# A change to a kernel

A Trainium2 kernel in raw Bass. Each change is traced through the code before it is run; then its result is given, and at the end why.

## The inputs

From the reference program:

~~~python
kernel_name = 'mk_early_fusion_d1_tok_img768_r4_80e11c'
~~~

The reference program's inputs, by name, type and shape:

~~~text
x: float32 [64, 3, 224, 224]
txt: float32 [64, 77, 192]
L0_tok_weight: float32 [191, 769]
L0_tok_bias: float32 [191]
L0_attn_w_qkv: float32 [192, 576]
L0_attn_b_qkv: float32 [576]
L0_attn_scale: float32 [12]
L0_attn_w_proj: float32 [192, 192]
L0_attn_b_proj: float32 [192]
L0_ffn_w1: float32 [192, 96]
L0_ffn_b1: float32 [96]
L0_ffn_w2: float32 [96, 8]
L0_ffn_b2: float32 [8]
L0_ffn_down_w: float32 [8, 192, 256]
L0_ffn_down_b: float32 [8, 256]
L0_ffn_up_w: float32 [8, 256, 192]
L0_ffn_gamma: float32 [192]
L0_ffn_beta: float32 [192]
~~~

## The kernel

This version passes the check below. Parts that the changes do not touch are left out, as marked.

~~~python
from contextlib import ExitStack
import concourse.bass as bass
from concourse import mybir
ALU = mybir.AluOpType
ACT = mybir.ActivationFunctionType
AX = mybir.AxisListType
F32 = mybir.dt.float32
BF16 = mybir.dt.bfloat16
F32R = mybir.dt.float32r
LN_EPS = 1e-5
GATE_EPS = 1e-8
MASK = -1e30
# ... lines 13 to 15 left out
THIRD = 64
PAIRS = [(0, 1), (2, 0), (1, 2)]
STARTS = [0, 2 * THIRD, THIRD]
RIGHT = [0, 1, 2, 0, 1]
NL = len(RIGHT)
# ... lines 21 to 23 left out
def thirds(pair):
    u, v = pair
    if v == u + 1:
        return [(slice(0, 128), slice(u * THIRD, (v + 1) * THIRD))]
    return [(slice(k * THIRD, (k + 1) * THIRD), slice(w * THIRD, (w + 1) * THIRD)) for k, w in enumerate(pair)]
def stack_parts(raw_w, top, stack):
# ... lines 30 to 35 stand in the diff
    ident_bf = ctx.enter_context(nc.sbuf_tensor("ident_bf", [96, 96], BF16))
    neg_diag = ctx.enter_context(nc.sbuf_tensor("neg_diag", [96, 2, 96], BF16))
    zeroed = ctx.enter_context(nc.semaphore("c_zeroed"))
# ... lines 39 to 42 left out
    with nc.Block() as block:
        @block.gpsimd
        def _(pool):
# ... lines 46 to 48 left out
            for n, (view, size, fill) in enumerate(((ident[:], 128, 1.0), (ident_bf[:], 96, 1.0),
                                                    (neg_diag[:, 0, :], 96, MASK), (neg_diag[:, 1, :], 96, MASK))):
                nc.gpsimd.affine_select(out=view, in_=view, compare_op=ALU.not_equal, fill=fill, base=0,
                                        pattern=[[-1, size]], channel_multiplier=1).then_inc(first, 1)
# ... lines 53 to 55 left out
def tokenize(nc, ctx, sems, sb_const, x, tok_w, tok_bias, tokens):
# ... lines 57 to 60 left out
    R = IMG * NP
    G = B // IMG
    ROW = P16 * HW
    E = tok_w.shape[1] + 1
# ... lines 65 to 68 left out
    def sb(name, shape, dt=F32):
        return ctx.enter_context(nc.sbuf_tensor(name, shape, dt))
# ... lines 71 to 85 left out
    turned = [ctx.enter_context(nc.psum_tensor(f"t_turned{n}", [128, BANK], F32)) for n in range(4)]
# ... lines 87 to 99 left out
    stored = [sem(f"t_stored{p}") for p in range(2)]
    zt_done = sem("t_zt_done")
    out_rows = tokens.rearrange("b (hp wp) e -> (b hp) (wp e)", wp=NP)
    with nc.Block() as block:
# ... lines 104 to 122 left out
        def _(pe):
            pe.wait_ge(weights_in, 48)
            pe.wait_ge(sb_const["ident_ready"], 1)
            def turn(g, p, w, first):
                n = g * NP + w
                pe.wait_ge(gathered, n + 1)
                for half in range(2):
                    bank = turned[2 * (w % 2) + half]
# ... lines 131 to 160 left out
        def _(dve):
# ... lines 162 to 170 left out
            def group(g, p, first, last):
                for w in range(NP + 1):
# ... lines 173 to 177 left out
                    if w < NP:
# ... lines 179 to 187 left out
                        nc.vector.scalar_tensor_tensor(time_bias[w % 2][:], w_time[:], tnew[p][:, w:w + 1],
                                                       bias_bc[:], ALU.mult, ALU.add).then_inc(tb_done, 1)
                    if w > 0:
                        if w == 1 and not first:
                            dve.wait_ge(stored[p], 8 * g - 8 * p)
                        dve.wait_ge(prod_ready, n)
                        dve.wait_ge(tb_done, n)
                        nc.vector.tensor_tensor(tok[p][:, w - 1, 1:E], prod[(w - 1) % 2][0:R, 0:E - 1],
                                                time_bias[(w - 1) % 2][:], ALU.add).then_inc(z_done, 1)
# ... lines 197 to 206 left out
        def _(act):
# ... lines 208 to 213 left out
            def time_features(g, p):
                act.wait_ge(sq_done, (g + 1) * NP)
                nc.scalar.activation(tnew[p][:], ssq[p][:], ACT.Sqrt, bias=1.0).then_inc(tnew_ready, 1)
# ... lines 217 to 223 left out
            def group(g, p, first, last):
# ... lines 225 to 242 left out
                nc.scalar.activation(tok[p][:, :, 0], ssz[p][:], ACT.Sqrt, bias=1.0).then_inc(zt_done, 1)
                act.wait_ge(zt_done, g + 1)
                rows = out_rows[bass.ds(g * R, R)]
                act.dma_start(rows, tok[p][:].rearrange("r w e -> r (w e)")).then_inc(stored[p], 16)
# ... lines 247 to 257 left out
            for p in range(2):
                act.wait_ge(stored[p], 8 * G)
def attend(nc, ctx, sems, sb_const, tokens, txt, w_qk, b_qk, w_v, b_v, scale, w_proj, b_proj, mixed):
    NI, NT, E = mixed.shape
    IMG_T = tokens.shape[1]
    H = scale.shape[0]
    D = E // H
    T = 3
    TP = 96
    LAST = NT - (T - 1) * TP
    PAD = T * TP
# ... lines 269 to 280 left out
    def sb(name, shape, dt=F32):
        return ctx.enter_context(nc.sbuf_tensor(name, shape, dt))
# ... lines 283 to 287 left out
    w_top = sb("a_w_top", [128, 3, 3 * E])
# ... lines 289 to 300 left out
    mv = sb("a_mv", [96, T, 2])
    veps = sb("a_veps", [96, T])
    rstd = sb("a_rstd", [96, T])
# ... lines 304 to 321 left out
    st = ctx.enter_context(nc.psum_tensor("a_st", [128, T, BANK], F32))
# ... lines 323 to 329 left out
    pool_own = sem("a_pool_own")
# ... lines 331 to 353 left out
    stored = [sem(f"a_stored{r}") for r in range(3)]
# ... lines 355 to 365 left out
    class Step:
# ... lines 367 to 392 left out
        def bank(self, unit):
# ... lines 394 to 404 left out
    def wait(eng, semaphore, value):
        if not (isinstance(value, int) and value <= 0):
            eng.wait_ge(semaphore, value)
    N_WEIGHTS = 13
    with nc.Block() as block:
        @block.sync
        def _(sp):
            def dma(out, in_, semaphore, **kw):
                sp.dma_start(out, in_, **kw).then_inc(semaphore, 16)
# ... lines 414 to 423 left out
            def load_tokens(dst, n, semaphore):
                img = tokens[bass.ds(n, 1)].rearrange("a t e -> (a t) e")
                dma(dst[:, 0:2, :], img[0:2 * TP].rearrange("(t p) e -> p t e", p=TP), semaphore)
                dma(dst[0:IMG_T - 2 * TP, 2, :], img[2 * TP:IMG_T], semaphore)
                dma(dst[IMG_T - 2 * TP:LAST, 2, :], txt[bass.ds(n, 1)].rearrange("a t e -> (a t) e"), semaphore)
# ... lines 429 to 433 left out
            def step(st_):
                if st_.next is not None:
                    n, k, r = st_.next
                    wait(sp, hn_ready, T * (n - 2))
                    load_tokens(h_front[r], n, hf_in[r])
                if st_.next_finish is not None:
                    n, k, r = st_.next_finish
                    wait(sp, h2_done, 2 * (n - 2))
# ... lines 442 to 444 left out
                if st_.front is not None:
                    n, k, r = st_.front
                    wait(sp, st_ready, H * (n - 2))
# ... lines 448 to 470 left out
            for r in range(3):
                sp.wait_ge(stored[r], 32 * len(range(r, NI, 3)))
        @block.gpsimd
        def _(pool):
            nc.gpsimd.memset(minus_half[:], -0.5)
            for r in range(3):
                nc.gpsimd.memset(v_st[r][:], 0.0).then_inc(pool_own, 1)
            for r in range(3):
                pool.wait_ge(pool_own, 3)
                nc.gpsimd.memset(v_st[r][:, :, :, D:D + 1], 1.0).then_inc(pool_own, 1)
            for r in range(3):
                pool.wait_ge(pool_own, 6)
# ... lines 483 to 485 left out
                last.then_inc(pool_own, 1)
            pool.wait_ge(pool_own, 9)
            pool.nop().then_inc(cleared, 1)
            OWN = 9
            def normalise(image, st_):
                n, k, r = image
                pool.wait_ge(stats, 2 * T * (n + 1))
                settled(pool, sb_const)
                nc.gpsimd.tensor_scalar(veps[:], mv[:, :, 1], LN_EPS, None, ALU.add).then_inc(pool_own, 1)
                pool.wait_ge(pool_own, OWN + 2 * n + 1)
                nc.gpsimd.tensor_tensor(rstd[:], veps[:], minus_half[:], ALU.pow).then_inc(pool_own, 1)
                pool.wait_ge(pool_own, OWN + 2 * n + 2)
                if st_ is not None:
                    pool.wait_ge(work_ready, st_.seq("t1") + 1)
                settled(pool, sb_const)
                for t in range(T):
                    for o, size in ((E, THIRD), (0, E)):
                        last = nc.gpsimd.tensor_scalar(hn[:, t, o:o + size], h_front[r][:, t, 0:size], mv[:, t, 0:1],
                                                       rstd[:, t:t + 1], ALU.subtract, ALU.mult)
                    last.then_inc(hn_ready, 1)
# ... lines 506 to 516 left out
            def step(st_):
                if st_.finish is not None:
                    n, k, r = st_.finish
                    pool.wait_ge(hr_in[r], 48 * (k + 1))
                    nc.gpsimd.tensor_tensor(h_res[r][:], h_res[r][:], bp_bc[:], ALU.add).then_inc(res_ready, 1)
# ... lines 522 to 531 left out
                if st_.front is not None:
                    pool.wait_ge(split, 4 * st_.front[0] + 3)
                    nc.gpsimd.tensor_tensor(parts[:, 2], qk_rest[:], parts[:, 1], ALU.subtract).then_inc(split, 1)
# ... lines 535 to 540 left out
        def _(pe):
            def unit(name, st_):
# ... lines 543 to 545 left out
                wait(pe, work_free[st_.bank(name)], st_.turns(name))
                if name in NEEDS:
                    made_from = NEEDS[name]
                    pe.wait_ge(work_free[st_.bank(made_from)], st_.turns(made_from) + 1)
# ... lines 550 to 605 left out
            def step(st_):
                for h in range(H):
                    if st_.core is not None:
                        n, k, r = st_.core
                        wait(pe, exp_done, H * n + h)
# ... lines 611 to 614 left out
                    if st_.maxima is not None:
# ... lines 616 to 618 left out
                        wait(pe, max_done, H * n + h)
# ... lines 620 to 626 left out
        def _(act):
            def unit(name, st_):
# ... lines 629 to 633 left out
                if kind == "x":
                    ins = nc.scalar.copy(oT[:, j, 0:NT], wb[:, 0:NT])
                elif kind == "t":
                    n = st_.front[0]
                    if j == 0:
                        wait(act, hn_low_third, n)
                        wait(act, hn_low, n)
# ... lines 641 to 644 left out
                    act.sem_inc(work_free[st_.bank(name)], 1)
                    return
                elif kind == "q":
                    wait(act, split, 4 * st_.front[0])
                    ins = nc.scalar.activation(qk[:, j, :], wb[0:96, 0:NT], ACT.Identity, bias=bqk_s[:, j:j + 1],
                                               scale=scl[:, j:j + 1] if j < 2 else 1.0)
                elif kind == "n":
                    ins = nc.scalar.activation(onT[:, j, :], wb[0:96, 0:PAD], ACT.Identity, bias=bv[:, j:j + 1])
                else:
                    t0, nt = ((0, 2), (2, 1))[j]
                    dst = v_st[st_.front[2]][:, t0:t0 + nt, :, 0:D]
                    ins = nc.scalar.copy(dst, wb[0:96, 0:nt * E].rearrange("p (t h d) -> p t h d", t=nt, d=D))
                ins.then_inc(work_free[st_.bank(name)], 1)
# ... lines 658 to 675 left out
            nc.scalar.copy(bqk_s[:, 2:4], bqk[:, 2:4]).then_inc(sb_const["bias_scaled"], 1)
            for m in range(2):
                nc.scalar.activation(bqk_s[:, m:m + 1], bqk[:, m:m + 1], ACT.Identity,
                                     scale=scl[:, m:m + 1]).then_inc(sb_const["bias_scaled"], 1)
# ... lines 680 to 686 left out
        def _(dve):
# ... lines 688 to 702 left out
            def statistics(image):
                n, k, r = image
                dve.wait_ge(hf_in[r], 48 * (k + 1))
                wait(dve, hn_ready, T * n)
# ... lines 707 to 710 left out
                for t in range(T):
                    nc.vector.bn_aggr(mv[:, t, :], bst[:, t, :]).then_inc(stats, 1)
            def unit(name, st_):
# ... lines 714 to 718 left out
                if kind == "m":
# ... lines 720 to 726 left out
                    nc.vector.scalar_tensor_tensor(m_lo[j][:], wb[0:H // 2, 0:PAD], -1.0, m_hi[j][:],
                                                   ALU.mult, ALU.subtract).then_inc(m_ready[j], 1)
# ... lines 729 to 738 left out
                else:
                    n, k, r = st_.finish
                    if j == 0:
                        dve.wait_ge(res_ready, n + 1)
                        wait(dve, stored[r], 32 * k)
                    t0, nt = ((0, 2), (2, 1))[j]
                    ins = nc.vector.tensor_tensor(h_out[r][:, t0:t0 + nt, :].rearrange("p t e -> p (t e)"),
                                                  wb[0:96, 0:nt * E],
                                                  h_res[r][:, t0:t0 + nt, :].rearrange("p t e -> p (t e)"), ALU.add)
                    ins.then_inc(h2_done, 1)
                    dve.wait_ge(h2_done, 2 * n + j + 1)
                    dve.sem_inc(free, 1)
            def split_part(i, st_):
                n, k, r = st_.front
                if i == 0:
                    for q in ("q2", "q3"):
                        dve.wait_ge(work_free[st_.bank(q)], st_.turns(q) + 1)
# ... lines 756 to 760 left out
                if i == 0:
                    ins = nc.vector.tensor_copy(parts[:, 0], qk[:])
                elif i == 1:
                    ins = nc.vector.tensor_tensor(qk_rest[:], qk[:], parts[:, 0], ALU.subtract)
                else:
                    ins = nc.vector.tensor_copy(parts[:, 1], qk_rest[:])
                ins.then_inc(split, 1)
            def take_parts(image):
                n = image[0]
                dve.wait_ge(hn_turned, 2 * n + 2)
                wait(dve, hn_high, n)
                wait(dve, hn_low, n)
                wait(dve, hn_low_third, n)
                high_bits(nc.vector, hn_top[:], hnT[:]).then_inc(hn_top_ready, 1)
                dve.wait_ge(hn_top_ready, n + 1)
                rows, pair = slice(THIRD, 128), slice(PAD, 2 * PAD)
                nc.vector.tensor_tensor(hn_st[rows, 1, :], hnT[rows, pair], hn_top[rows, pair], ALU.subtract
                                        ).then_inc(hn_low_third, 1)
            def step(st_):
                for h in range(H):
# ... lines 781 to 792 left out
                    if st_.next is not None and h == 3:
                        statistics(st_.next)
# ... lines 795 to 797 left out
            nc.vector.memset(w_st[THIRD:128, NL - 1, :].bitcast(F32), 0.0).then_inc(w_top_ready, 1)
            high_bits(nc.vector, w_top[:], raw_qkv[:]).then_inc(w_top_ready, 1)
            dve.wait_ge(w_top_ready, 2)
            for o, whole, part in stack_parts(raw_qkv[:], w_top[:], w_st[:])[1]:
                last = nc.vector.tensor_tensor(o, whole, part, ALU.subtract)
            last.then_inc(w_parts, 1)
            steps(dve, step)
def mix_experts(nc, ctx, sems, sb_const, mixed, w1, b1, w2, b2, down_w, down_b, up_w, gamma, beta, out):
    NE, E, DH = down_w.shape
    RH = w1.shape[1]
    TP, T = 112, 4
    N = TP * T
    src = mixed.rearrange("b t e -> (b t) e")
    dst = out.rearrange("b t e -> (b t) e")
    NTILE = src.shape[0] // N
    M2 = DH // 128
    TOP_K = 2
    assert src.shape[0] == NTILE * N and NTILE >= 7 and E == 192 and RH == 96
    ident = sb_const["ident"]
    def sb(name, shape, dt=F32):
        return ctx.enter_context(nc.sbuf_tensor(name, shape, dt))
    def sem(name):
# ... lines 820 to 828 stand in the diff
    up_low = sb("m_up_low", [128, NE, M2, E], F32R)
    down_b_sb = sb("m_downb", [128, NE, M2])
    b1_sb = sb("m_b1", [RH, 1])
    w2_sb = sb("m_w2", [RH, NE])
    b2_bc = sb("m_b2", [TP, T, NE])
    gamma_bc = sb("m_gamma", [TP, 1, E])
    beta_bc = sb("m_beta", [TP, 1, E])
    minus_half = sb("m_mh", [TP, T])
# ... lines 837 to 853 stand in the diff
    ex = sb("m_ex", [TP, T, NE])
    total = sb("m_total", [TP, T])
# ... lines 856 to 867 left out
    z = [sb(f"m_z{a}", [128, M2, N]) for a in range(2)]
    z_top = [sb(f"m_z_top{a}", [128, M2, N]) for a in range(2)]
    z_high = [sb(f"m_zh{a}", [128, M2, N], F32R) for a in range(2)]
    z_low = [sb(f"m_zl{a}", [128, M2, N], F32R) for a in range(2)]
    acc = [sb(f"m_acc{p}", [TP, T, E]) for p in range(2)]
# ... lines 873 to 875 left out
    fb = [ps(f"m_front{n}") for n in range(2)]
# ... lines 877 to 880 left out
    pool_own = sem("m_pool_own")
    xn_ready = sem("m_xn_ready")
    hb_ready = sem("m_hb_ready")
    front_ready = sem("m_front_ready")
    front_free = sem("m_front_free")
# ... lines 886 to 896 left out
    raw_in = [sem(f"m_raw_in_{w}") for w in ("w1", "down", "up")]
# ... lines 898 to 903 left out
    acc_done = sem("m_acc_done")
    fstats = sem("m_fstats")
# ... lines 906 to 912 stand in the diff
            self.first = isinstance(self.s, int) and self.s == 0
            fixed = isinstance(k, int)
            self.next = self._tile(k, p, -1) if not fixed or self.s + 1 < NTILE else None
            self.front = self._tile(k, p, 0) if not fixed or self.s < NTILE else None
            self.experts = self._tile(k, p, 1) if not fixed or 1 <= self.s <= NTILE else None
            self.end = self._tile(k, p, 2) if not fixed or 2 <= self.s <= NTILE + 1 else None
# ... lines 919 to 930 left out
            do(Step(s // 2, s % 2))
    def wait(eng, semaphore, value):
# ... lines 933 to 940 stand in the diff
        which = 0 if i == 0 else 1 if i < UP else 2
        if which == 2:
            raw_w = raw_up[:, i - UP]
            top = w_top[i % 2][:, 0:M2 * E].rearrange("p (a o) -> p a o", a=M2)
# ... lines 945 to 952 stand in the diff
        for i, (k, a, b) in enumerate(pairs):
            last = pe.matmul(o, left[a](k), right[b](k),
                             start=(i == 0), stop=(i == len(pairs) - 1))
        return last
    with nc.Block() as block:
        @block.sync
        def _(sp):
            def dma(o, i, semaphore, **kw):
                sp.dma_start(o, i, **kw).then_inc(semaphore, 16)
            def load(tile):
                n, k, p = tile
# ... lines 964 to 972 stand in the diff
                dma(down_b_sb[:, :, m], down_b[:, m * 128:(m + 1) * 128].rearrange("n p -> p n"), weights_in,
                    allow_slow_non_contiguous=True)
# ... lines 975 to 983 stand in the diff
                dma(raw_up[:, :, m, :], up_w[:, m * 128:(m + 1) * 128, :].rearrange("n p o -> p n o"), raw_in[2])
            def step(st):
                if st.next is not None and not st.first:
                    n, k, p = st.next
                    wait(sp, xn_ready, T * (n - 1))
                    wait(sp, hb_ready, n - 1)
                    load(st.next)
                if st.end is not None:
                    n, k, p = st.end
                    sp.wait_ge(final, FINAL_OPS * (n + 1))
                    rows = dst[bass.ds(n * N, N)].rearrange("(t p) e -> p t e", p=TP)
                    dma(rows, y[p][:], stored[p])
            steps(sp, step)
            for p in range(2):
                sp.wait_ge(stored[p], 16 * len(range(p, NTILE, 2)))
        @block.gpsimd
        def _(pool):
# ... lines 1001 to 1003 left out
            nc.gpsimd.affine_select(out=lower[:], in_=lower[:], compare_op=ALU.is_gt, fill=0.0, base=0,
                                    pattern=[[1, NE], [-1, NE]], channel_multiplier=0).then_inc(lower_ready, 1)
# ... lines 1006 to 1015 stand in the diff
                nc.gpsimd.tensor_tensor(h_beta[p][:], h_in[p][:], beta_bc[:].to_broadcast([TP, T, E]),
                                        ALU.add).then_inc(hb_ready, 1)
            def finish(tile, part):
                n, k, p = tile
# ... lines 1020 to 1040 stand in the diff
                pool.wait_ge(z_top_ready, NE * n + e + 1)
                wait(pool, up_ready, 2 * (NE * n + e - 1))
                nc.gpsimd.tensor_tensor(z_low[e % 2][:, 1, :], z[e % 2][:, 1, :], z_top[e % 2][:, 1, :],
                                        ALU.subtract).then_inc(z_low_rest, 1)
            def step(st):
                for e in range(NE):
                    if st.experts is not None:
                        low_z(e, st)
                    if st.next is not None and e == 3:
                        deviation(st.next)
                    if st.end is not None and e in (1, 3, 4):
                        finish(st.end, (1, 3, 4).index(e))
# ... lines 1053 to 1057 left out
            deviation((0, 0, 0))
            steps(pool, step)
        @block.tensor
# ... lines 1061 to 1076 stand in the diff
                    if isinstance(n, int) and n == 0:
                        pe.wait_ge(zeros, 2)
                        pe.wait_ge(w_high, 1)
                        pe.wait_ge(w_low, 1)
                    last = stacked(bank[0:RH, 0:N], w1_st[:], x_st[p])
                else:
                    for t in range(T):
                        last = pe.matmul(bank[0:TP, t * NE:(t + 1) * NE], uT[:, t * TP:(t + 1) * TP], w2_sb[:],
# ... lines 1085 to 1091 stand in the diff
                n, k, p = st.experts
                if isinstance(n, int) and n == 0:
                    pe.wait_ge(w_high, e + 2)
# ... lines 1095 to 1098 left out
                for m in range(M2):
                    wait(pe, z_ready, M2 * (NE * n + e - 2) + m + 1)
                    stacked(hid[M2 * (e % 2) + m][:, 0:N], down_st[:, e, :, m * 128:(m + 1) * 128], x_st[p]
                            ).then_inc(hid_ready, 1)
            def up(e, tile):
                n, k, p = tile
                if isinstance(n, int) and n == 0:
                    pe.wait_ge(w_high, UP + e + 1)
                    pe.wait_ge(w_low, UP + e + 1)
# ... lines 1108 to 1110 left out
                for j in range(T // 2):
                    wait(pe, acc_done, T * (NE * n + e - 1) + 2 * j + 2)
                    for i in range(2):
                        rows = slice((2 * j + i) * TP, (2 * j + i + 1) * TP)
                        last = three_passes(pe, upb[j][0:TP, i * E:(i + 1) * E],
                                            (lambda m: z_high[e % 2][:, m, rows], lambda m: z_low[e % 2][:, m, rows]),
                                            (lambda m: up_high[:, e, m, :], lambda m: up_low[:, e, m, :]), M2)
                    last.then_inc(up_ready, 1)
            def step(st):
                for e in range(NE):
# ... lines 1121 to 1127 stand in the diff
                    if e > 0 and st.experts is not None:
                        up(e - 1, st.experts)
            pe.wait_ge(weights_in, 16 * N_WEIGHTS)
            steps(pe, step)
        @block.scalar
# ... lines 1133 to 1150 stand in the diff
                for m in range(M2):
                    act.wait_ge(hid_ready, M2 * (NE * n + e) + m + 1)
                    if m == 0:
                        wait(act, z_low_ready, NE * n + e - 1)
                        wait(act, z_low_rest, NE * n + e - 1)
                    nc.scalar.activation(z[e % 2][:, m, :], hid[M2 * (e % 2) + m][:, 0:N], ACT.Gelu,
                                         bias=down_b_sb[:, e, m:m + 1]).then_inc(z_ready, 1)
            def high_z(e, st):
                n, k, p = st.experts
                act.wait_ge(z_top_ready, NE * n + e + 1)
                wait(act, up_ready, 2 * (NE * n + e - 1))
                nc.scalar.copy(z_high[e % 2][:], z_top[e % 2][:]).then_inc(z_high_ready, 1)
# ... lines 1163 to 1171 stand in the diff
                    act.wait_ge(w_top_ready, i + 1)
                    for o, top in high:
                        last = nc.scalar.copy(o, top)
# ... lines 1175 to 1187 stand in the diff
                    if st.experts is not None:
# ... lines 1189 to 1199 stand in the diff
            def statistics(tile):
                n, k, p = tile
                dve.wait_ge(h_loaded[p], 16 * (k + 1))
                wait(dve, xn_ready, T * n)
                for t in range(T):
                    nc.vector.bn_stats(bst[:, t, :], h_in[p][:, t, :]).then_inc(stats, 1)
                dve.wait_ge(stats, 2 * T * n + T)
# ... lines 1207 to 1229 stand in the diff
                dve.wait_ge(acc_done, T * NE * (n + 1))
                for t in range(T):
                    nc.vector.bn_stats(fst[:, t, :], acc[p][:, t, :]).then_inc(fstats, 1)
                dve.wait_ge(fstats, 2 * T * n + T)
                settled(dve, sb_const)
                for t in range(T):
                    nc.vector.bn_aggr(fmv[:, t, :], fst[:, t, :]).then_inc(fstats, 1)
            def gate(tile, part):
                n, k, p = tile
                count = [(0, 3, 7, 11)[part]]
                def chain(ins):
                    count[0] += 1
                    ins.then_inc(gate_step, 1)
                    dve.wait_ge(gate_step, GATE_OPS * n + count[0])
                def wide(tile_, shape=(TP, T, NE)):
                    return tile_[:].unsqueeze(2).to_broadcast(list(shape))
# ... lines 1246 to 1253 stand in the diff
                    chain(nc.vector.tensor_tensor(shifted[:], logits[:], wide(lmax), ALU.subtract))
                elif part == 1:
                    dve.wait_ge(ex_ready, n + 1)
                    chain(nc.vector.tensor_reduce(total[:], ex[:], AX.X, ALU.add))
                    chain(nc.vector.reciprocal(rtotal[:], total[:]))
                    chain(nc.vector.tensor_tensor(routing[:], ex[:], wide(rtotal), ALU.mult))
                    chain(nc.vector.tensor_tensor(above[:], others, own, ALU.is_gt))
                elif part == 2:
                    chain(nc.vector.tensor_tensor(equal[:], others, own, ALU.is_equal))
                    chain(nc.vector.tensor_tensor(tie[:].rearrange("p t e j -> p t (e j)"),
                                                  equal[:].rearrange("p t e j -> p t (e j)"),
                                                  lower[:].rearrange("p e j -> p (e j)").unsqueeze(1)
                                                  .to_broadcast([TP, T, NE * NE]), ALU.mult))
                    chain(nc.vector.tensor_tensor(ahead[:], above[:], tie[:], ALU.add))
                    chain(nc.vector.tensor_reduce(rank[:], ahead[:], AX.X, ALU.add))
                else:
                    chain(nc.vector.scalar_tensor_tensor(sparse[:], rank[:], float(TOP_K), routing[:],
                                                         ALU.is_lt, ALU.mult))
                    chain(nc.vector.tensor_reduce(kept[:], sparse[:], AX.X, ALU.add))
                    chain(nc.vector.tensor_scalar(kept_eps[:], kept[:], GATE_EPS, None, ALU.add))
                    chain(nc.vector.reciprocal(rkept[:], kept_eps[:]))
                    assert count[0] == GATE_OPS
# ... lines 1276 to 1282 stand in the diff
                high_bits(nc.vector, x_top[:], xT[:]).then_inc(x_top_ready, 1)
                dve.wait_ge(x_top_ready, n + 1)
                rows = slice(THIRD, 128)
                nc.vector.tensor_tensor(x_st[p][rows, 1, :], xT[rows, 1, :], x_top[rows, 1, :], ALU.subtract
                                        ).then_inc(x_low_third, 1)
            def split_z(e, st):
                n, k, p = st.experts
                dve.wait_ge(z_ready, M2 * (NE * n + e + 1))
                wait(dve, z_high_ready, NE * n + e - 1)
                wait(dve, z_low_rest, NE * n + e - 1)
                high_bits(nc.vector, z_top[e % 2][:], z[e % 2][:]).then_inc(z_top_ready, 1)
                dve.wait_ge(z_top_ready, NE * n + e + 1)
                wait(dve, up_ready, 2 * (NE * n + e - 1))
                nc.vector.tensor_tensor(z_low[e % 2][:, 0, :], z[e % 2][:, 0, :], z_top[e % 2][:, 0, :],
                                        ALU.subtract).then_inc(z_low_ready, 1)
            def split_weights(first, end):
                for i in range(first, end):
                    which, raw_w, top, _, low = weight_split(i)
                    if i in (0, 1, UP):
                        dve.wait_ge(raw_in[which], 16 * RAW_PARTS[which])
# ... lines 1303 to 1305 left out
                    high_bits(nc.vector, top, raw_w).then_inc(w_top_ready, 1)
                    dve.wait_ge(w_top_ready, i + 1)
                    for o, whole, part in low:
                        last = nc.vector.tensor_tensor(o, whole, part, ALU.subtract)
                    last.then_inc(w_low, 1)
            def sums(e, tile):
# ... lines 1312 to 1318 stand in the diff
                    if e > 0:
                        dve.wait_ge(acc_done, T * (NE * n + e - 1) + t + 1)
                    before = xn[p] if e == 0 else acc[p]
                    nc.vector.scalar_tensor_tensor(acc[p][:, t, :], upb[t // 2][0:TP, (t % 2) * E:(t % 2 + 1) * E],
                                                   gates[p][:, t, e:e + 1], before[:, t, 0:E], ALU.mult, ALU.add
                                                   ).then_inc(acc_done, 1)
            def step(st):
                if st.first:
                    split_weights(0, 1)
# ... lines 1328 to 1334 stand in the diff
                    return
                for e in range(NE):
                    if st.experts is not None:
                        split_z(e, st)
                        if e > 0:
                            sums(e - 1, st.experts)
                    if st.end is not None and e == 0:
                        sums(NE - 1, st.end)
# ... lines 1343 to 1364 stand in the diff
                 w1, b1, w2, b2, down_w, down_b, up_w, gamma, beta, out):
    B, NT, E = out.shape
    tokens = nc.dram_tensor("tokens_scratch", (B, NT - txt.shape[1], E), F32).ap()
    mixed = nc.dram_tensor("mixed_scratch", (B, NT, E), F32).ap()
    with ExitStack() as sems:
# ... lines 1370 to 1372 left out
        with ExitStack() as ctx:
            attend(nc, ctx, sems, sb_const, tokens, txt, w_qk, b_qk, w_v, b_v, scale, w_proj, b_proj, mixed)
        with ExitStack() as ctx:
            mix_experts(nc, ctx, sems, sb_const, mixed, w1, b1, w2, b2, down_w, down_b, up_w, gamma, beta, out)
def by_head_pair(a, E=192, H=12):
# ... lines 1378 to 1389 left out
    E = w_qkv.shape[0]
# ... lines 1391 to 1406 left out
~~~

## The check

Each version is built for the chip and then run in the instruction-level simulator with its race detector on. The run must end, and the outputs must be finite and agree with the reference within bounds. A version can fail by a data race, a semaphore race, a deadlock, NaN or inf, wrong values, a read of memory that it has not written, or a refusal by the build. The simulator fills memory that was never written with NaN and refuses most reads of bytes that still belong to an earlier tile. The race detector takes semaphore waits and drains, with what follows from them, as order. Queue order serves between TensorE's matmuls and transposes, except in the row-tile case below; on another engine it does not order a compute instruction's write after an earlier compute instruction's read, whatever the distance. It also counts as data races, when nothing orders them, two engines on one PSUM bank and 32-partition quadrant, reads included; two matmuls from different row tiles of one tiling mode into one bank and quadrant; and two Pool instructions in which different Q7 cores both read or both write the same 16 partitions, the cores being counted from each operand's start partition. A wait on an engine's compute instruction covers its earlier compute instructions. Most reads of SBUF or PSUM bytes last written under another tensor's name are refused, padding included.

## Change 1, to the kernel above

~~~diff
--- before.py
+++ after.py
@@ -30,6 +30,13 @@
     a, b = slice(0, THIRD), slice(THIRD, 128)
     high = [(stack[b, 1], top[b, 1]), (stack[:, 2], top[:, 2]), (stack[:, 3], top[:, 0]), (stack[a, 4], top[a, 1])]
     low = [(stack[:, 0], raw_w[:, 0], top[:, 0]), (stack[a, 1], raw_w[a, 1], top[a, 1])]
+    return high, low
+MOVING = [0, 0, 1, 2, 2]
+WINDOWS = [0, THIRD]
+def stack_windows(raw_w, top, stack):
+    a, b = slice(0, THIRD), slice(THIRD, 128)
+    high = [(stack[:, 0], top[:, 0]), (stack[a, 2], top[a, 0]), (stack[b, 2], top[b, 1]), (stack[:, 3], top[:, 1])]
+    low = [(stack[:, 1], raw_w[:, 0], top[:, 0]), (stack[b, 4], raw_w[b, 1], top[b, 1])]
     return high, low
 def constants(nc, ctx):
     ident = ctx.enter_context(nc.sbuf_tensor("ident", [128, 128], F32))
@@ -820,9 +827,9 @@
         return sems.enter_context(nc.semaphore(name))
     def ps(name):
         return ctx.enter_context(nc.psum_tensor(name, [128, BANK], F32))
-    raw = sb("m_raw", [128, NE * 3 * DH])
-    raw_w1 = sb("m_raw_w1", [128, 3, RH])
-    w_top = [sb(f"m_w_top{a}", [128, 3 * DH]) for a in range(2)]
+    raw = sb("m_raw", [128, NE * 2 * DH])
+    raw_w1 = sb("m_raw_w1", [128, 2, RH])
+    w_top = [sb(f"m_w_top{a}", [128, 2 * DH]) for a in range(2)]
     w1_st = sb("m_w1_st", [128, NL, RH], F32R)
     down_st = sb("m_down_st", [128, NE, NL, DH], F32R)
     up_high = sb("m_up_high", [128, NE, M2, E], F32R)
@@ -837,17 +844,17 @@
     lower = sb("m_lower", [TP, NE, NE])
     h_in = [sb(f"m_h{p}", [TP, T, E]) for p in range(2)]
     h_beta = [sb(f"m_hb{p}", [TP, T, E]) for p in range(2)]
-    xn = [sb(f"m_x{p}", [TP, T, E + THIRD]) for p in range(2)]
-    xT = sb("m_xT", [128, 3, N])
-    x_top = sb("m_x_top", [128, 3, N])
+    xn = [sb(f"m_x{p}", [TP, T, E]) for p in range(2)]
+    xT = sb("m_xT", [128, 2, N])
+    x_top = sb("m_x_top", [128, 2, N])
     x_st = [sb(f"m_x_st{p}", [128, 3, N], F32R) for p in range(2)]
     uT = sb("m_uT", [RH, N])
     bst = sb("m_bst", [TP, T, 6])
     mv = sb("m_mv", [TP, T, 2])
-    rstd = sb("m_rstd", [TP, T, 2])
+    rstd = sb("m_rstd", [TP, T, 4])
     fst = sb("m_fst", [TP, T, 6])
     fmv = sb("m_fmv", [TP, T, 2])
-    frstd = sb("m_frstd", [TP, T, 2])
+    frstd = sb("m_frstd", [TP, T, 4])
     logits = sb("m_logits", [TP, T, NE])
     lmax = sb("m_lmax", [TP, T])
     shifted = sb("m_shifted", [TP, T, NE])
@@ -906,7 +913,7 @@
     final = sem("m_final")
     stored = [sem(f"m_stored{p}") for p in range(2)]
     GATE_OPS = 15
-    FINAL_OPS = 5
+    FINAL_OPS = 7
     class Step:
         def __init__(self, k, p):
             self.s = 2 * k + p
@@ -933,8 +940,8 @@
         if not (isinstance(value, int) and value <= 0):
             eng.wait_ge(semaphore, value)
     N_WEIGHTS = 7
-    RAW_PARTS = [4, 4, 2]
-    raw_down = raw[:].rearrange("p (n j o) -> p n j o", n=NE, j=3)
+    RAW_PARTS = [2, 2, 2]
+    raw_down = raw[:].rearrange("p (n j o) -> p n j o", n=NE, j=2)
     raw_up = raw[:, 0:NE * M2 * E].rearrange("p (n m o) -> p n m o", n=NE, m=M2)
     UP = NE + 1
     def weight_split(i):
@@ -945,8 +952,8 @@
             return which, raw_w, top, [(up_high[:, i - UP], top)], [(up_low[:, i - UP], raw_w, top)]
         raw_w, stack = (raw_down[:, i - 1], down_st[:, i - 1]) if which else (raw_w1[:], w1_st[:])
         size = stack.shape[2]
-        top = w_top[i % 2][:, 0:3 * size].rearrange("p (a o) -> p a o", a=3)
-        high, low = stack_parts(raw_w, top, stack)
+        top = w_top[i % 2][:, 0:2 * size].rearrange("p (a o) -> p a o", a=2)
+        high, low = stack_windows(raw_w, top, stack)
         return which, raw_w, top, high, low
     def three_passes(pe, o, left, right, chunks):
         pairs = [(k, a, b) for a, b in ((0, 1), (1, 0), (0, 0)) for k in range(chunks)]
@@ -964,9 +971,8 @@
                 rows = src[bass.ds(n * N, N)].rearrange("(t p) e -> p t e", p=TP)
                 dma(h_in[p][:], rows, h_loaded[p])
             load((0, 0, 0))
-            for j, pair in enumerate(PAIRS):
-                for o, i in thirds(pair):
-                    dma(raw_w1[o, j, :], w1[i], raw_in[0])
+            for j, start in enumerate(WINDOWS):
+                dma(raw_w1[:, j, :], w1[start:start + 128], raw_in[0])
             dma(b1_sb[:], b1.rearrange("(p a) -> p a", a=1), weights_in)
             dma(w2_sb[:], w2, weights_in)
             for m in range(M2):
@@ -975,9 +981,8 @@
             for row, tile, size in ((gamma, gamma_bc, E), (beta, beta_bc, E), (b2, b2_bc, NE)):
                 shape = [TP, tile.shape[1], size]
                 dma(tile[:], row.rearrange("(a b o) -> a b o", a=1, b=1).to_broadcast(shape), weights_in)
-            for j, pair in enumerate(PAIRS):
-                for o, i in thirds(pair):
-                    dma(raw_down[o, :, j, :], down_w[:, i, :].rearrange("n p o -> p n o"), raw_in[1])
+            for j, start in enumerate(WINDOWS):
+                dma(raw_down[:, :, j, :], down_w[:, start:start + 128, :].rearrange("n p o -> p n o"), raw_in[1])
             load((1, 0, 1))
             sp.wait_ge(w_low, UP)
             for m in range(M2):
@@ -1006,10 +1011,15 @@
             def deviation(tile):
                 n, k, p = tile
                 pool.wait_ge(stats, 2 * T * (n + 1))
+                if not (isinstance(n, int) and n == 0):
+                    pool.wait_ge(xn_ready, T * n)
                 settled(pool, sb_const)
-                nc.gpsimd.tensor_scalar(rstd[:, :, 0], mv[:, :, 1], LN_EPS, None, ALU.add).then_inc(pool_own, 1)
-                pool.wait_ge(pool_own, 2 * n + 1)
+                nc.gpsimd.tensor_scalar(rstd[:, :, 0], mv[:, :, 1], LN_EPS, 1.0, ALU.add, ALU.mult).then_inc(pool_own, 1)
+                nc.gpsimd.tensor_scalar(rstd[:, :, 2], mv[:, :, 0], -1.0, 0.0, ALU.mult, ALU.add).then_inc(pool_own, 1)
+                pool.wait_ge(pool_own, 4 * n + 2)
                 nc.gpsimd.tensor_tensor(rstd[:, :, 1], rstd[:, :, 0], minus_half[:], ALU.pow).then_inc(pool_own, 1)
+                pool.wait_ge(pool_own, 4 * n + 3)
+                nc.gpsimd.tensor_tensor(rstd[:, :, 3], rstd[:, :, 2], rstd[:, :, 1], ALU.mult).then_inc(pool_own, 1)
             def residual(tile):
                 n, k, p = tile
                 wait(pool, final, FINAL_OPS * (n - 1))
@@ -1020,21 +1030,28 @@
                 if part == 0:
                     pool.wait_ge(fstats, 2 * T * (n + 1))
                     settled(pool, sb_const)
-                    nc.gpsimd.tensor_scalar(frstd[:, :, 0], fmv[:, :, 1], LN_EPS, None, ALU.add).then_inc(final, 1)
-                    pool.wait_ge(final, FINAL_OPS * n + 1)
+                    nc.gpsimd.tensor_scalar(frstd[:, :, 0], fmv[:, :, 1], LN_EPS, 1.0, ALU.add, ALU.mult
+                                            ).then_inc(final, 1)
+                    nc.gpsimd.tensor_scalar(frstd[:, :, 2], fmv[:, :, 0], -1.0, 0.0, ALU.mult, ALU.add
+                                            ).then_inc(final, 1)
+                    pool.wait_ge(final, FINAL_OPS * n + 2)
                     nc.gpsimd.tensor_tensor(frstd[:, :, 1], frstd[:, :, 0], minus_half[:], ALU.pow).then_inc(final, 1)
+                    pool.wait_ge(final, FINAL_OPS * n + 3)
+                    nc.gpsimd.tensor_tensor(frstd[:, :, 3], frstd[:, :, 2], frstd[:, :, 1], ALU.mult
+                                            ).then_inc(final, 1)
                 elif part == 1:
-                    pool.wait_ge(final, FINAL_OPS * n + 3)
+                    pool.wait_ge(final, FINAL_OPS * n + 5)
                     nc.gpsimd.tensor_tensor(y[p][:], y[p][:], gamma_bc[:].to_broadcast([TP, T, E]), ALU.mult
                                             ).then_inc(final, 1)
                 else:
-                    pool.wait_ge(final, FINAL_OPS * n + 4)
+                    pool.wait_ge(final, FINAL_OPS * n + 6)
                     pool.wait_ge(hb_ready, n + 1)
                     nc.gpsimd.tensor_tensor(y[p][:], y[p][:], h_beta[p][:], ALU.add).then_inc(final, 1)
             def low_x(tile):
                 n, k, p = tile
                 pool.wait_ge(x_top_ready, n + 1)
-                nc.gpsimd.tensor_tensor(x_st[p][:, 2, :], xT[:, 2, :], x_top[:, 2, :], ALU.subtract
+                rows = slice(0, THIRD)
+                nc.gpsimd.tensor_tensor(x_st[p][rows, 1:3, :], xT[rows, :, :], x_top[rows, :, :], ALU.subtract
                                         ).then_inc(x_low_ready, 1)
             def low_z(e, st):
                 n, k, p = st.experts
@@ -1061,16 +1078,16 @@
         def _(pe):
             def front(u, st):
                 n, k, p = st.front
-                bank = fb[(p + u) % 2]
-                wait(pe, front_free, 5 * n + u - (1 if u in (1, 2) else 0))
-                if u < 3:
+                bank = fb[u % 2]
+                wait(pe, front_free, 4 * n + (0, 0, 2, 3)[u])
+                if u < 2:
                     if u == 0:
                         pe.wait_ge(xn_ready, T * (n + 1))
-                    start = STARTS[u]
+                    start = WINDOWS[u]
                     for t in range(T):
                         last = pe.transpose(bank[0:128, t * TP:(t + 1) * TP], xn[p][:, t, start:start + 128],
                                             ident[0:TP, 0:TP])
-                elif u == 3:
+                elif u == 2:
                     pe.wait_ge(x_high_ready, n + 1)
                     pe.wait_ge(x_low_third, n + 1)
                     pe.wait_ge(x_low_ready, n + 1)
@@ -1085,7 +1102,7 @@
                                          start=True, stop=True)
                 last.then_inc(front_ready, 1)
             def stacked(o, left, right):
-                for i, j in enumerate(RIGHT):
+                for i, j in enumerate(MOVING):
                     last = pe.matmul(o, left[:, i, :], right[:, j, :], start=(i == 0), stop=(i == NL - 1))
                 return last
             def down(e, st):
@@ -1121,7 +1138,7 @@
                     if st.experts is not None:
                         down(e, st)
                     if st.front is not None:
-                        for u in ((0, 1), (2,), (), (), (3,), (4,), (), ())[e]:
+                        for u in ((0, 1), (), (), (2,), (3,), (), (), ())[e]:
                             front(u, st)
                     if e == 0 and st.end is not None:
                         up(NE - 1, st.end)
@@ -1133,18 +1150,18 @@
         def _(act):
             def front(u, st):
                 n, k, p = st.front
-                if u == 4:
+                if u == 3:
                     act.wait_ge(gate_step, GATE_OPS * n + 3)
                     nc.scalar.activation(ex[:], shifted[:], ACT.Exp).then_inc(ex_ready, 1)
                     return
-                act.wait_ge(front_ready, 5 * n + u + 1)
-                if u < 3:
+                act.wait_ge(front_ready, 4 * n + u + 1)
+                if u < 2:
                     if u == 0:
                         wait(act, x_low_third, n)
                         wait(act, x_low_ready, n)
-                    ins = nc.scalar.copy(xT[:, u, :], fb[(p + u) % 2][:, 0:N])
+                    ins = nc.scalar.copy(xT[:, u, :], fb[u % 2][:, 0:N])
                 else:
-                    ins = nc.scalar.activation(uT[:], fb[(p + u) % 2][0:RH, 0:N], ACT.Gelu, bias=b1_sb[:, 0:1])
+                    ins = nc.scalar.activation(uT[:], fb[u % 2][0:RH, 0:N], ACT.Gelu, bias=b1_sb[:, 0:1])
                 ins.then_inc(front_free, 1)
             def gelu(e, st):
                 n, k, p = st.experts
@@ -1163,9 +1180,24 @@
             def high_x(tile):
                 n, k, p = tile
                 act.wait_ge(x_top_ready, n + 1)
-                for rows, j in ((slice(0, 128), 0), (slice(0, THIRD), 1)):
-                    last = nc.scalar.copy(x_st[p][rows, j, :], x_top[rows, j, :])
+                for rows, j, window in ((slice(0, 128), 0, 0), (slice(THIRD, 128), 2, 1)):
+                    last = nc.scalar.copy(x_st[p][rows, j, :], x_top[rows, window, :])
                 last.then_inc(x_high_ready, 1)
+            def normalise(tile):
+                n, k, p = tile
+                act.wait_ge(pool_own, 4 * n + 4)
+                wait(act, acc_done, T * NE * (n - 2) + T)
+                for t in range(T):
+                    nc.scalar.activation(xn[p][:, t, :], h_in[p][:, t, :], ACT.Identity, bias=rstd[:, t, 3:4],
+                                         scale=rstd[:, t, 1:2]).then_inc(xn_ready, 1)
+            def final_normalise(tile):
+                n, k, p = tile
+                act.wait_ge(final, FINAL_OPS * n + 4)
+                wait(act, stored[p], 16 * k)
+                for t in range(T):
+                    last = nc.scalar.activation(y[p][:, t, :], acc[p][:, t, :], ACT.Identity, bias=frstd[:, t, 3:4],
+                                                scale=frstd[:, t, 1:2])
+                last.then_inc(final, 1)
             def high_weights(first, end):
                 for i in range(first, end):
                     _, _, _, high, _ = weight_split(i)
@@ -1175,13 +1207,14 @@
                     last.then_inc(w_high, 1)
             def step(st):
                 if st.first:
-                    for u in range(3):
+                    for u in range(2):
                         front(u, st)
                     high_weights(0, 1)
                     high_x(st.front)
+                    front(2, st)
+                    high_weights(1, UP)
+                    normalise(st.next)
                     front(3, st)
-                    high_weights(1, UP)
-                    front(4, st)
                     high_weights(UP, UP + NE)
                     return
                 for e in range(NE):
@@ -1189,11 +1222,16 @@
                         gelu(e, st)
                         high_z(e, st)
                     if st.front is not None:
-                        for u in ((0, 1), (2,), (), (), (3,), (4,), (), ())[e]:
+                        for u in ((0, 1), (), (), (2,), (), (3,), (), ())[e]:
                             front(u, st)
-                    if st.front is not None and e == 2:
+                    if st.front is not None and e == 1:
                         high_x(st.front)
+                    if st.end is not None and e == 2:
+                        final_normalise(st.end)
+                    if st.next is not None and e == 5:
+                        normalise(st.next)
             act.wait_ge(weights_in, 16 * N_WEIGHTS)
+            normalise((0, 0, 0))
             steps(act, step)
         @block.vector
         def _(dve):
@@ -1207,23 +1245,6 @@
                 settled(dve, sb_const)
                 for t in range(T):
                     nc.vector.bn_aggr(mv[:, t, :], bst[:, t, :]).then_inc(stats, 1)
-            def normalise(tile):
-                n, k, p = tile
-                dve.wait_ge(pool_own, 2 * n + 2)
-                wait(dve, acc_done, T * NE * (n - 2) + T)
-                for t in range(T):
-                    for o, size in ((E, THIRD), (0, E)):
-                        last = nc.vector.tensor_scalar(xn[p][:, t, o:o + size], h_in[p][:, t, 0:size],
-                                                       mv[:, t, 0:1], rstd[:, t, 1:2], ALU.subtract, ALU.mult)
-                    last.then_inc(xn_ready, 1)
-            def final_normalise(tile):
-                n, k, p = tile
-                dve.wait_ge(final, FINAL_OPS * n + 2)
-                wait(dve, stored[p], 16 * k)
-                for t in range(T):
-                    last = nc.vector.tensor_scalar(y[p][:, t, :], acc[p][:, t, :], fmv[:, t, 0:1],
-                                                   frstd[:, t, 1:2], ALU.subtract, ALU.mult)
-                last.then_inc(final, 1)
             def final_statistics(tile):
                 n, k, p = tile
                 wait(dve, final, FINAL_OPS * n)
@@ -1246,8 +1267,8 @@
                 others = routing[:].unsqueeze(2).to_broadcast([TP, T, NE, NE])
                 own = routing[:].unsqueeze(3).to_broadcast([TP, T, NE, NE])
                 if part == 0:
-                    dve.wait_ge(front_ready, 5 * n + 5)
-                    chain(nc.vector.tensor_tensor(logits[:].rearrange("p t e -> p (t e)"), fb[p][0:TP, 0:T * NE],
+                    dve.wait_ge(front_ready, 4 * n + 4)
+                    chain(nc.vector.tensor_tensor(logits[:].rearrange("p t e -> p (t e)"), fb[1][0:TP, 0:T * NE],
                                                   b2_bc[:].rearrange("p t e -> p (t e)"), ALU.add))
                     dve.sem_inc(front_free, 1)
                     chain(nc.vector.tensor_reduce(lmax[:], logits[:], AX.X, ALU.max))
@@ -1276,7 +1297,7 @@
                     nc.vector.tensor_tensor(gates[p][:], sparse[:], wide(rkept), ALU.mult).then_inc(gates_ready, 1)
             def split_x(tile):
                 n, k, p = tile
-                dve.wait_ge(front_free, 5 * n + 3)
+                dve.wait_ge(front_free, 4 * n + 2)
                 wait(dve, x_high_ready, n)
                 wait(dve, x_low_ready, n)
                 wait(dve, x_low_third, n)
@@ -1312,7 +1333,7 @@
                 n, k, p = tile
                 if e == 0:
                     dve.wait_ge(gates_ready, n + 1)
-                    wait(dve, final, FINAL_OPS * (n - 2) + 3)
+                    wait(dve, final, FINAL_OPS * (n - 2) + 5)
                 for t in range(T):
                     if t % 2 == 0:
                         dve.wait_ge(up_ready, 2 * (NE * n + e) + t // 2 + 1)
@@ -1328,7 +1349,6 @@
                     split_x(st.front)
                     split_weights(1, UP)
                     statistics(st.next)
-                    normalise(st.next)
                     for part in range(4):
                         gate(st.front, part)
                     split_weights(UP, UP + NE)
@@ -1343,22 +1363,15 @@
                         final_statistics(st.end)
                     if st.front is not None and e == 1:
                         split_x(st.front)
-                    if st.end is not None and e == 2:
-                        final_normalise(st.end)
                     if st.next is not None and e == 3:
                         statistics(st.next)
-                    if st.next is not None and e == 4:
-                        normalise(st.next)
-                    if st.front is not None and e >= 5:
-                        gate(st.front, e - 5)
-                if st.front is not None:
-                    gate(st.front, 3)
+                    if st.front is not None and e >= 4:
+                        gate(st.front, e - 4)
             gates_ready = sb_const["gates_ready"]
             dve.wait_ge(lower_ready, 3)
-            for stack in (w1_st[THIRD:128, NL - 1, :], down_st[THIRD:128, :, NL - 1, :]):
+            for stack in (w1_st[0:THIRD, NL - 1, :], down_st[0:THIRD, :, NL - 1, :]):
                 nc.vector.memset(stack.bitcast(F32), 0.0).then_inc(zeros, 1)
             statistics((0, 0, 0))
-            normalise((0, 0, 0))
             dve.wait_ge(weights_in, 16 * N_WEIGHTS)
             steps(dve, step)
 def early_fusion(nc, x, txt, tok_w, tok_bias, w_qk, b_qk, w_v, b_v, scale, w_proj, b_proj,
~~~

### Trace

1. The diff in order.
 - New `MOVING`, `WINDOWS` and `stack_windows`.
 - `raw`, `raw_w1` and `w_top` go from three chunks to two; `xn` to E columns; `xT`, `x_top` to two windows; `rstd`, `frstd` to four columns.
 - `FINAL_OPS` 5 to 7; `RAW_PARTS` to [2, 2, 2]; weight DMAs per window.
 - Pool `deviation` makes four ops and waits for `xn_ready`; `finish` part 0 makes four ops; `low_x` covers rows 0:64, two windows.
 - PE and ACT fronts have four units on `fb[u % 2]`.
 - `normalise` and `final_normalise` move from DVE to ACT. Gates start at e = 4. The zero rows become 0:64.

2. Do the stacks form the right product over 192 features? Window 0 holds 0..127, window 1 holds 64..191. In `x_st`, slot 0 is high 0..127. Slot 1 is low 0..63 (Pool, rows a) and low 128..191 (DVE, rows b). Slot 2 is low 64..127 (Pool) and high 128..191 (ACT). The five matmuls with `MOVING = [0, 0, 1, 2, 2]` give:
 - W high × x high on 0..127;
 - W low × x high on 0..127;
 - W high 0..63 and 128..191 × x low;
 - W high 64..127 × x low, with W high 128..191 × x high;
 - zeros on rows a, and W low 128..191 × x high.
 Each of the three kept products appears once per feature. Stack slot 4 rows a come from the memset on `0:THIRD`, rows b from `low`, so nothing is unwritten. The x writers cover disjoint pieces.

3. Weight loads: w1 has two DMAs, 32 on `raw_in[0]`; down has two; up has M2 = 2. These match `RAW_PARTS`. All 128 rows of each window are loaded. `w_top` has 512 columns and up needs 384. `raw_up` needs 384 per expert out of 512. `weights_in` still receives seven DMAs. The buffers shrink, so space closes.

4. Front banks. Units 0, 1, 2 are freed by ACT, unit 3 by DVE. The PE waits are 4n, 4n, 4n+2, 4n+3. For n = 0: transposes go to banks 0 and 1; unit 2 takes bank 0 after both copies; unit 3 takes bank 1 after the Gelu, which also supplies `uT`. For n = 1, unit 0 waits for 4, the DVE logits increment. DVE reads `fb[1]` after `front_ready` 4n+4. No two engines share a bank at once, and each count has a single possible order of increments. The `uT` rewrite follows `front_ready` 4n+3, after the PE has read the old `uT`.

5. `deviation`: is any Pool reuse unordered? Two ops raise `pool_own` to 4n+2, waited; pow gives 4n+3, waited; mult gives 4n+4. ACT waits for 4n+4. The next tile rewrites `rstd` only after `xn_ready >= T * n`, which ACT's reads of tile n-1 precede and which implies the earlier Pool ops finished. DVE's rewrite of `bst` and `mv` waits for the same count, reached through Pool and ACT. Both `tensor_scalar` forms are arithmetic on SBUF, all starting at partition 0.

6. `normalise` on ACT: scale is rstd and bias is -mean·rstd, both [112, 1] SBUF pointers, as the Trainium skill's ScalarE page allows (`out = func(scale * in + bias)`). Overwriting `xn[p]` needs tile n-2's readers done: DVE's by `acc_done` 32(n-2)+4, PE's transposes by ACT's own earlier `front_ready` wait. At n = 1 the value is -28 and `wait` drops it; at n = 2 it is 4. DVE reads the new `xn` in `sums(0)` after its `front_free` wait, which follows ACT's normalise. `h_in[p]` is reloaded after `xn_ready` T(n-1) and `hb_ready` n-1, covering ACT, DVE and Pool.

7. `final` counts: Pool 1, 2 (waited), 3 (waited), 4; ACT waits for 4 and gives 5; Pool 6 and 7. `sums` waits for 7(n-2)+5, which is ACT's last read of `acc[p]`. `final_statistics` waits for 7n before `fst` and `fmv` change. `frstd` is rewritten after Pool's own wait for 7(n-1)+5. `y[p]` is guarded by `stored[p]` 16k, with k earlier stores of that parity. These close.

8. First step, in search of a cycle. ACT: normalise(0), fronts 0 and 1, w1 high, `high_x`, front 2, weights 1..8, normalise(1), front 3. normalise(1) needs `pool_own` 8, hence DVE `statistics(1)` after its down splits; these need nothing later on ACT. The tile-1 load precedes `sp.wait_ge(w_low, UP)`. DVE gate part 0 follows statistics and needs PE front 3, which needs `front_free` 3 from ACT's front 2. Front 3 on ACT then gets `gate_step` 3. No cycle.

9. Middle step, tile n in front. ACT e = 1 `high_x` needs DVE `sums(0)`, then PE `up(0)`, fed by e = 0 work. PE e = 3 runs front 2 before `up(2)`. If Pool ran `low_x` after its e = 3 `deviation`, that would wait on statistics, `sums(2)` and `up(2)`: a cycle. The call of `low_x` is in left-out lines. The printed lines show no such placement, so no failure follows from them. PE front 3 at e = 4 needs ACT's e = 3 Gelu. DVE gate 0 at e = 4 follows `sums(3)`, whose `up(3)` comes after front 3. ACT's Exp at e = 5 needs gate 0, and gate part 1 at e = 5 needs that Exp; `high_z(5)` before it needs `split_z(5)` and PE's `up(3)`. `final_normalise` at e = 2 needs Pool's e = 1 part 0. These close.

10. Gate reuse: part 3 now runs at e = 7. `gates[p]` was last read by `sums(7)` of tile n-2 at e = 0, completed by the `acc_done` wait in `final_statistics`. `sparse` and `rkept` are free after the `gates_ready` wait in `sums(0)`. `ex` and `shifted` are ordered by `ex_ready` and the gate chain. In the tail steps absent tiles skip both sides alike.

11. `x_st[p]` reuse: tile n's writers follow `front_free` 4n+2, hence PE transposes queued after the downs of tile n-2. A wait on those transposes covers the earlier matmuls.

12. No fault is met on the printed lines. The riskiest new access is ACT's write and Pool's rewrite around `xn` and `rstd`, closed by `acc_done` and by `pool.wait_ge(xn_ready, T * n)`. The remaining risk is the unseen Pool slot of `low_x` against the earlier PE front 2. The forecast is a pass.

Verdict before the run: it passes the check (chance of passing: 86 in 100).

### Result

The version passed the check. It also gave the right result on a Trainium2 chip.

## Why change 1 passed

A near version read memory that it had not written, or went out of bounds:

~~~text
RuntimeError: Attempt to read data for sbuf tensor m_w1_st (id: 85) accessed memory that's potentially conflicting with
  - a_w_st (line 289, 
~~~

From that version to this one:

~~~diff
--- before.py
+++ after.py
@@ -1012,7 +1012,7 @@
                 n, k, p = tile
                 pool.wait_ge(stats, 2 * T * (n + 1))
-                settled(pool, sb_const)
                 if not (isinstance(n, int) and n == 0):
                     pool.wait_ge(xn_ready, T * n)
+                settled(pool, sb_const)
                 nc.gpsimd.tensor_scalar(rstd[:, :, 0], mv[:, :, 1], LN_EPS, 1.0, ALU.add, ALU.mult).then_inc(pool_own, 1)
                 nc.gpsimd.tensor_scalar(rstd[:, :, 2], mv[:, :, 0], -1.0, 0.0, ALU.mult, ALU.add).then_inc(pool_own, 1)
@@ -1223,5 +1223,5 @@
                         high_z(e, st)
                     if st.front is not None:
-                        for u in ((0, 1), (), (), (2,), (3,), (), (), ())[e]:
+                        for u in ((0, 1), (), (), (2,), (), (3,), (), ())[e]:
                             front(u, st)
                     if st.front is not None and e == 1:
@@ -1269,5 +1269,5 @@
                 if part == 0:
                     dve.wait_ge(front_ready, 4 * n + 4)
-                    chain(nc.vector.tensor_tensor(logits[:].rearrange("p t e -> p (t e)"), fb[p][0:TP, 0:T * NE],
+                    chain(nc.vector.tensor_tensor(logits[:].rearrange("p t e -> p (t e)"), fb[1][0:TP, 0:T * NE],
                                                   b2_bc[:].rearrange("p t e -> p (t e)"), ALU.add))
                     dve.sem_inc(front_free, 1)
@@ -1366,11 +1366,9 @@
                     if st.next is not None and e == 3:
                         statistics(st.next)
-                    if st.front is not None and e >= 5:
-                        gate(st.front, e - 5)
-                if st.front is not None:
-                    gate(st.front, 3)
+                    if st.front is not None and e >= 4:
+                        gate(st.front, e - 4)
             gates_ready = sb_const["gates_ready"]
             dve.wait_ge(lower_ready, 3)
-            for stack in (w1_st[THIRD:128, NL - 1, :], down_st[THIRD:128, :, NL - 1, :]):
+            for stack in (w1_st[0:THIRD, NL - 1, :], down_st[0:THIRD, :, NL - 1, :]):
                 nc.vector.memset(stack.bitcast(F32), 0.0).then_inc(zeros, 1)
             statistics((0, 0, 0))
~~~

Slot `NL - 1` of the weight stack is the easiest place to break. Under `stack_windows`, the only write there is `(stack[b, 4], raw_w[b, 1], top[b, 1])`, rows 64 to 127, while `stacked` issues `pe.matmul(o, left[:, i, :], right[:, j, :], ...)` over all 128 rows. Rows 0 to 63 must therefore come from the memset. The old `stack_parts` did the reverse: its high list writes `stack[a, 4]`, so the zeros stood on `THIRD:128`.

The line that removes this fault is `for stack in (w1_st[0:THIRD, NL - 1, :], down_st[0:THIRD, :, NL - 1, :])`, with `pe.wait_ge(zeros, 2)` before the first read. The near version zeroed `w1_st[THIRD:128, NL - 1, :]` and left rows 0 to 63 of that slot without a writer. Its message names `m_w1_st` and bytes that may conflict with `a_w_st`, an attention-stage tensor. The instruction is not named; it is likely the last matmul (`i = 4`, which reads slot `NL - 1`) of the first unit-2 call of `stacked`. The other differing lines add no such hole in `m_w1_st`.

The rule, that most reads of bytes last written under another tensor's name are refused, comes from the check's text and the message. What the near version would give on a chip was not run.

The trace in hindsight. The forecast was right. Step 2 decided it: it mapped all five products and found that slot 4 rows a "come from the memset on `0:THIRD`", with rows b from `low`; the memset on rows a is exactly what the near version lacked. Step 12 chose `xn` and `rstd` as the riskiest access; the near run points to the zeroed rows. Step 9 rested on a left-out line, the place where Pool calls `low_x`; the pass settles that no deadlock arose from it in the simulator or in the chip run.

To carry over. When stacked matmul weights are packed into a new layout, list for every slot which partitions each copy, subtraction and memset writes, and check that together they cover all rows the matmul reads. A zero fill must move with the hole it fills.
